# A change to a kernel

A Trainium2 kernel in Tile. Each change is traced through the code before it is run; then its result is given, and at the end why.

## The inputs

From the reference program:

~~~python
kernel_name = 'mk_decoder_postln_d1_seqx_r4_360cb6'
~~~

The reference program's inputs, by name, type and shape:

~~~text
x: float32 [16, 256, 512]
ctx_2048: float32 [16, 256, 512]
mask_Bx1x2048_fk1: float32 [16, 1, 512]
L0_attn_W_in_states: float32 [1024, 512]
L0_attn_W_in_gates: float32 [1024, 512]
L0_attn_conv_w: float32 [1024, 4]
L0_attn_conv_b: float32 [1024]
L0_attn_W_dt: float32 [128, 1024]
L0_attn_W_b: float32 [16, 1024]
L0_attn_W_c: float32 [16, 1024]
L0_attn_W_dtproj: float32 [1024, 128]
L0_attn_b_dtproj: float32 [1024]
L0_attn_A_log: float32 [1024, 16]
L0_attn_D: float32 [1024]
L0_attn_W_out: float32 [512, 1024]
L0_xattn_Wq: float32 [256, 256]
L0_xattn_bq: float32 [256]
L0_xattn_Wk: float32 [256, 256]
L0_xattn_bk: float32 [256]
L0_xattn_Wv: float32 [256, 256]
L0_xattn_bv: float32 [256]
L0_ffn_w_gate_up: float32 [4096, 512]
L0_ffn_w_down: float32 [512, 2048]
~~~

## The kernel

This version passes the check below. Parts that the changes do not touch are left out, as marked.

~~~python
# ... lines 1 to 3 stand in the diff
from concourse import mybir
from concourse.masks import make_identity
from concourse._compat import with_exitstack
F32 = mybir.dt.float32
F32R = mybir.dt.float32r
BF16 = mybir.dt.bfloat16
FP8 = mybir.dt.float8e4
AF = mybir.ActivationFunctionType
ALU = mybir.AluOpType
AX = mybir.AxisListType
PSUM = bass.MemoryType.PSUM
DRAM = bass.MemoryType.DRAM
P = 128
L = 256
H = 512
DI = 1024
NS = 16
NDT = DI // P
NH = 16
HD = 16
F = 2048
G = 2
NEG = 1000000.0
DSC = 0.25
MAGIC = 12582912.0
LN_EPS = 1e-5
Q_EPS = 1e-5
# ... lines 31 to 47 stand in the diff
    nc = tc.nc
    NB = x.shape[0]
    cp = ctx.enter_context(tc.tile_pool(name="const", bufs=1))
    mp = ctx.enter_context(tc.tile_pool(name="mamba", bufs=1))
    ap_ = ctx.enter_context(tc.tile_pool(name="attn", bufs=1))
    ps = ctx.enter_context(tc.tile_pool(name="ps", bufs=1, space=PSUM))
    dr = ctx.enter_context(tc.tile_pool(name="dram", bufs=1, space=DRAM))
    uid = [0]
    def nm(s):
        uid[0] += 1
        return f"{s}_{uid[0]}"
    def after(later, earlier, sync=False):
        k = mybir.DependencyClass.Sync if sync else mybir.DependencyClass.NoSync
        tc.add_manual_dep(later.ins, earlier.ins.name, mybir.DependencyInfo(k, mybir.DependencyReason.DATA), reason="order")
    def const(shape, dt, s):
        return cp.tile(shape, dt, tag=s, name=s)
    def mt(tag, shape, bufs, dt=F32):
        return mp.tile(shape, dt, tag=tag, name=nm(tag), bufs=bufs)
    def at(tag, shape, bufs, dt=F32):
        return ap_.tile(shape, dt, tag=tag, name=nm(tag), bufs=bufs)
    def qk(shape, dt=F32):
# ... lines 69 to 78 stand in the diff
        t, n = BANK[k]
        return ps.tile(shape, F32, tag=t, name=nm(t), bufs=n)
    ident = const([P, P], F32, "ident")
    make_identity(nc, ident)
    dv = const([P, NDT, 23], F32, "dv")
    nc.sync.dma_start(out=dv, in_=dvec)
    cw = const([P, NDT, 5], F32, "cw")
    nc.vector.tensor_scalar(cw, dv[:, :, 0:5], 0.5, None, ALU.mult)
    mhalf = const([P, 2], F32, "mhalf")
    nc.vector.memset(mhalf, -0.5)
    nmag = const([P, 1], F32, "nmag")
# ... lines 90 to 96 stand in the diff
    nc.scalar.activation(al, al, AF.Exp)
    A = const([P, NDT, NB4, NS // NB4], F32, "A")
    for n in range(NB4):
        r = slice(n * DB, (n + 1) * DB)
        src = al[r].rearrange("p t g (n j) -> p (t g) n j", n=NB4)[:, :, n, :]
        nc.vector.tensor_scalar(A[r].rearrange("p t g j -> p (t g) j"), src, -1.0, None, ALU.mult)
    sel = const([P, DB], F32, "sel")
    nc.vector.tensor_reduce(sel, ident.rearrange("p (n d) -> p d n", n=NB4), AX.X, ALU.add)
    dA_t = []
    for i in range(2):
        t = ps.tile([P, 2, L], F32, tag=f"dA{i}", name=f"dA{i}", bufs=1)
        nc.vector.memset(t[:, :, 0:1], 0.0)
        dA_t.append(t)
    dA_i = [0]
    av_t = ps.tile([P, 2, L], F32, tag="av", name="av", bufs=1)
    avl = [None]
    vaug_f = const([P, 4, NH * VW + 16], F32, "vaug")
    nc.gpsimd.memset(vaug_f, 1.0)
    vaug = vaug_f[:, :, : NH * VW].rearrange("p s (h v) -> p s h v", v=VW)
    sq_t = [dr.tile([NH, KROWS, H], F32, tag=f"sq{i}", name=f"sq{i}") for i in range(2)]
# ... lines 117 to 127 stand in the diff
        nc.sync.dma_start(out=msk, in_=mask.rearrange("b o t -> (b o) t"))
        g = qf([NB, H])
        nc.vector.tensor_scalar(g, msk, -1.0, NEG / DSC, ALU.add, ALU.mult)
        for src, rq, rk in ((msk, (0, 1, 2), None), (g, (3, 4, 5), (0, 2, 1))):
            hi = qk([NB, H], F32R)
            nc.scalar.copy(hi, src)
            lo = qk([NB, H], F32R)
            nc.vector.tensor_tensor(lo, src, hi.bitcast(F32), ALU.subtract)
            for r, t in zip(rq, (hi, hi, lo)):
                nc.sync.dma_start(out=mrow_q[r], in_=t.bitcast(F32))
            if rk is not None:
                for r, t in zip(rk, (hi, hi, lo)):
                    nc.sync.dma_start(out=mrow_k[r], in_=t.bitcast(F32))
        o = qk([KROWS, H])
        nc.vector.memset(o, 1.0)
        z = qk([KROWS, H])
# ... lines 144 to 146 left out
        for i in range(2):
            for t_, f_ in ((sq_t[i], z), (sk_t[i], o)):
                for r0, r1 in ((0, 2), (RM + 6, KROWS)):
                    n = r1 - r0
                    nc.sync.dma_start(
                        out=t_[:, r0:r1, :].rearrange("h r t -> r h t"),
                        in_=f_[r0:r1, None, :].broadcast_to([n, NH, H]),
                    )
    gu_q = dr.tile([8, P, 4 * 512], FP8, tag="gu_q", name="gu_q")
    dn_q = dr.tile([4, P, 4 * 512], FP8, tag="dn_q", name="dn_q")
    wsc = const([P, 2], F32, "wsc")
    wiv = const([P, 2], F32, "wiv")
    wst = const([P, 24], F32, "wst")
# ... lines 160 to 166 stand in the diff
        def stat(j):
            w = w_load(j)
            nc.vector.tensor_reduce(wst[:, j : j + 1], w, AX.XY, ALU.add, apply_absolute_value=True)
        def total():
            s2 = at("ws2", [P, 2], 1)
# ... lines 172 to 178 stand in the diff
            nc.vector.tensor_scalar(wsc[:, 1:2], pt[:, 1:2], 1.0 / (F * H), Q_EPS, ALU.mult, ALU.max)
            nc.vector.reciprocal(wiv, wsc)
        def quant(j):
            w = w_load(j)
            c, r = divmod(j, 2)
# ... lines 184 to 190 stand in the diff
        th = [lambda j=j: stat(j) for j in range(24)]
        th.append(total)
        th += [lambda j=j: quant(j) for j in range(24)]
        return th
    def layernorm(r, o):
        st = at("lst", [P, 2, 6], 2)
        mv = at("lmv", [P, 2, 2], 2)
        for i in range(2):
            nc.vector.bn_stats(st[:, i, :], r[:, i, :])
            nc.vector.bn_aggr(mv[:, i, :], st[:, i, :])
        rs = at("lrs", [P, 2], 2)
        nc.gpsimd.tensor_scalar(rs, mv[:, :, 1], LN_EPS, None, ALU.add)
        nc.gpsimd.tensor_tensor(rs, rs, mhalf, ALU.pow)
        nb = at("lnb", [P, 2], 2)
        nc.gpsimd.tensor_tensor(nb, mv[:, :, 0], rs, ALU.mult)
        nc.gpsimd.tensor_scalar(nb, nb, -1.0, None, ALU.mult)
        for i in range(2):
            nc.scalar.activation(o[:, i, :], r[:, i, :], AF.Identity, bias=nb[:, i : i + 1], scale=rs[:, i : i + 1])
    S = [{} for _ in range(NB)]
    def xload(b):
# ... lines 211 to 232 stand in the diff
                for j in (2, 1, 0):
                    s = 3 - j
                    nc.vector.scalar_tensor_tensor(
                        z[:, i, s:], hs[:, i, : L - s], cw[:, d, j : j + 1], z[:, i, s:], ALU.mult, ALU.add
                    )
            if d0 % 4 == 0:
                st["u"][d0 // 4] = mt("u", [P, 4, L], UB)
# ... lines 240 to 322 stand in the diff
            if len(done) < NB4:
                return
            red = mm_ps([P, 512], "E")
            for j in range(NS // NB4):
                for g, (h, _) in enumerate(done):
                    m = nc.tensor.matmul(
                        red[DB * g : DB * g + DB, :L], sel, h[:, j, :], start=j == 0, stop=j == NS // NB4 - 1, tile_position=(0, DB * g)
                    )
                    if j == 0 and g < NB4 - 1:
                        after(m, done[-1][1], True)
            done.clear()
# ... lines 334 to 350 stand in the diff
            if len(pend) > LAG:
# ... lines 352 to 364 stand in the diff
                c = at("ctx", [P, H], 2)
                nc.sync.dma_start(out=c, in_=ctx_in[b, k * P : (k + 1) * P, :])
                st["ctx"].append(c)
            mb = at("mb", [P, H], 1)
            nc.sync.dma_start(out=mb, in_=mask[b].broadcast_to([P, H]))
            st["mb"] = mb
# ... lines 371 to 379 stand in the diff
                nc.sync.dma_start(
                    out=st[dst][:, RM : RM + 6, :],
                    in_=src[:, b, :][None].broadcast_to([NH, 6, H]),
                )
        def split_store(m, p, bcol, dst, slots_hi, slots_lo):
            nc.vector.scalar_tensor_tensor(p, p, bqk_t[:, m, bcol : bcol + 1], st["mb"], ALU.add, ALU.mult)
            hi = qf([P, H], F32R)
# ... lines 387 to 422 stand in the diff
            u = st["u"][d0 // 4][:, d0 % 4 : d0 % 4 + 2, :]
            nc.vector.scalar_tensor_tensor(u, u, 0.5, g, ALU.mult, ALU.mult)
        def outproj_load():
# ... lines 426 to 445 stand in the diff
            for t_, src in ((QS, "sq"), (KS, "sk")):
                nc.sync.dma_start(out=t_, in_=st[src][2 * g : 2 * g + 2].rearrange("h r t -> (h r) t"))
            st[("QS", g)] = (QS, KS)
            st[("mx", g)] = at("mx", [P, G, 4], 3)
        def score(lhs, rhs, j, c):
            rows = slice(KROWS * j, KROWS * (j + 1))
            p = mm_ps([P, 512], "S")
            nc.tensor.matmul(
                p, lhs[rows, c * P : (c + 1) * P].bitcast(F32R), rhs[rows, :].bitcast(F32R), start=True, stop=True
            )
            return p
        def maxima(g):
            QS, KS = st[("QS", g)]
# ... lines 459 to 473 stand in the diff
            for j in range(G):
                if i < NH // G:
                    QS, KS = st[("QS", i)]
                    p = score(QS, KS, j, c)
                    nc.vector.tensor_reduce(st[("mx", i)][:, j, c : c + 1], p, AX.X, ALU.max)
            for j in range(G):
                if g >= 0:
                    QS, KS = st[("QS", g)]
                    p = score(KS, QS, j, c)
                    e = at("pT", [P, G, H], PTB) if j == 0 else e
                    x = nc.scalar.activation(e[:, j, :], p, AF.Exp, scale=DSC)
            if g >= 0:
# ... lines 486 to 488 left out
                for t in range(2):
                    for j in range(G):
                        k = 2 * t + j
                        c0 = (G * g + j) * VW
                        m = nc.tensor.matmul(
                            av[32 * k : 32 * k + 32, :],
                            vaug_f[:, c, c0 : c0 + 32],
                            e[:, j, t * L : (t + 1) * L],
                            start=c == 0,
                            stop=c == 3,
                            tile_position=(0, 32 * k),
                        )
                        if j < G - 1:
                            after(m, x, True)
                        if c == 0 and k == 0 and avl[0] is not None:
                            after(m, avl[0])
                        if c == 0 and k > 0:
                            after(m, first)
                        if k == 0:
# ... lines 508 to 555 stand in the diff
            nc.vector.tensor_reduce(ax, x2, AX.X, ALU.max, apply_absolute_value=True)
            nc.gpsimd.tensor_scalar(ax, ax, Q_EPS, None, ALU.max)
            rx = at("frx", [P, 2], 1)
            nc.vector.reciprocal(rx, ax)
            nc.gpsimd.tensor_scalar(rx, rx, 127.0, None, ALU.mult)
            cc = at("fcc", [P, 2], 2)
            nc.gpsimd.tensor_scalar(cc, ax, wsc[:, 0:1], 1.0 / 127.0, ALU.mult, ALU.mult)
            hc = at("fhc", [P, 2], 2)
            nc.gpsimd.tensor_scalar(hc, cc, 0.5, None, ALU.mult)
# ... lines 565 to 571 stand in the diff
            for k in range(4):
                p = mm_ps([P, 512], "F")
                for t in range(2):
# ... lines 575 to 593 stand in the diff
            for k in range(4):
                nc.tensor.matmul(pb, st["xqT"][:, k, t * P : (t + 1) * P], wb[:, k, :], start=k == 0, stop=k == 3)
            nc.vector.tensor_tensor(hb, hb, pb, ALU.mult)
# ... lines 597 to 603 stand in the diff
            nc.vector.tensor_scalar(am, am, c2, Q_EPS, ALU.mult, ALU.max)
            sh = at("fsh", [P, 1], 1)
            nc.vector.reciprocal(sh, am)
# ... lines 607 to 652 stand in the diff
        k, m = w.shape
        return np.ascontiguousarray(w.reshape(k // P, P, m).transpose(1, 0, 2))
    x = v["x"]
    win = np.concatenate([v["L0_attn_W_in_states"], v["L0_attn_W_in_gates"]], 0)
    wbc = np.concatenate([v["L0_attn_W_b"], v["L0_attn_W_c"]], 0)
    dvec = np.concatenate(
        [
            v["L0_attn_conv_w"],
            v["L0_attn_conv_b"][:, None],
# ... lines 662 to 667 left out
    wqkv = np.concatenate([v["L0_xattn_Wq"], v["L0_xattn_Wk"], v["L0_xattn_Wv"]], 0)
    bqk = np.stack([v["L0_xattn_bq"].reshape(2, P).T, v["L0_xattn_bk"].reshape(2, P).T], 2)
    return [
        ("x", x),
        ("xT", x.transpose(0, 2, 1)),
        ("ctx", v["ctx_2048"]),
        ("mask", v["mask_Bx1x2048_fk1"]),
        ("winT", tile_k(win.T)),
        ("wdtT", tile_k(v["L0_attn_W_dt"].T)),
        ("wbcT", tile_k(wbc.T)),
        ("wdpT", v["L0_attn_W_dtproj"].T),
        ("woutT", tile_k(v["L0_attn_W_out"].T)),
        ("dvec", tile_k(dvec)),
        ("wqkvT", tile_k(wqkv.T)),
        ("bqk", bqk),
        ("bv", v["L0_xattn_bv"][None, :]),
        ("wguT", tile_k(v["L0_ffn_w_gate_up"].T)),
        ("wdnT", tile_k(v["L0_ffn_w_down"].T)),
    ]
def _build(v):
    import numpy as np
    import concourse.bacc as bacc
    nc = bacc.Bacc("TRN2", target_bir_lowering=False, num_devices=1)
    arrays, args = {}, []
    for name, a in _layout(v):
        a = np.ascontiguousarray(a)
        arrays[f"in_{name}"] = a
        args.append(nc.dram_tensor(f"in_{name}", a.shape, mybir.dt.from_np(a.dtype), kind="ExternalInput").ap())
    args.append(nc.dram_tensor("out_0", v["x"].shape, F32, kind="ExternalOutput").ap())
# ... lines 697 to 699 left out
def kernel(**inputs):
    import numpy as np
    from concourse.bass_utils import run_bass_kernel_spmd
    v = {k: np.asarray(a) for k, a in inputs.items()}
# ... lines 704 to 706 left out
~~~

## The check

Each version is built for the chip and then run in the instruction-level simulator with its race detector on. The run must end, and the outputs must be finite and agree with the reference within bounds. A version can fail by a data race, a semaphore race, a deadlock, NaN or inf, wrong values, a read of memory that it has not written, or a refusal by the build. The simulator fills memory that was never written with NaN and refuses most reads of bytes that still belong to an earlier tile. Tile gives a tile its slot at its first write; tiles of one tag take their slots in the order in which the code first writes them, while other ready work may be reordered; a deadlock over slots is found when the kernel is built. The race detector takes semaphore waits and drains, with what follows from them, as order. Queue order serves between TensorE's matmuls and transposes, except in the row-tile case below; on another engine it does not order a compute instruction's write after an earlier compute instruction's read, whatever the distance. It also counts as data races, when nothing orders them, two engines on one PSUM bank and 32-partition quadrant, reads included; two matmuls from different row tiles of one tiling mode into one bank and quadrant; and two Pool instructions in which different Q7 cores both read or both write the same 16 partitions, the cores being counted from each operand's start partition. A wait on an engine's compute instruction covers its earlier compute instructions. Most reads of SBUF or PSUM bytes last written under another tensor's name are refused, padding included.

## Change 1, to the kernel above

~~~diff
--- before.py
+++ after.py
@@ -1,3 +1,4 @@
+import heapq
 from contextlib import ExitStack
 import concourse.bass as bass
 import concourse.tile as tile
@@ -31,17 +32,16 @@
 KROWS = 64
 R0 = 2
 RM = R0 + 3 * HD
-WIN = {'P': (-1.15, -0.888), 'R': (-0.611, -0.455), 'M': (0.0, 0.8), 'T': (0.476, 0.576), 'U': (0.812, 0.912), 'L': (0.991, 1.041), 'K': (0.773, 0.826), 'A': (1.018, 1.938), 'N': (2.099, 2.147), 'F': (2.57, 3.237), 'W': (0.0, 1.0)}
 UB = 4
 BANK = {k: ("mm", 2) for k in "PGOE"} | {k: ("sc", 3) for k in "VXKQSFDW"}
 VW = HD + 1
 NB4 = 4
 DB = P // NB4
-HB = 8
-PTB = 3
-QKB = 10
-F4B = 3
-LAG = 2
+HB = 7
+PTB = 2
+QKB = 8
+LEAD = 0.08
+LAG = 1
 S2 = 2
 @with_exitstack
 def decoder_kernel(ctx, tc, x, xT, ctx_in, mask, winT, wdtT, wbcT, wdpT, woutT, dvec, wqkvT, bqk, bv, wguT, wdnT, out):
@@ -69,10 +69,15 @@
         return ap_.tile(shape, dt, tag="qk", name=nm("qk"), bufs=QKB)
     def qf(shape, dt=F32):
         return ap_.tile(shape, dt, tag="qf", name=nm("qf"), bufs=4)
-    def f4(shape, dt=F32):
-        return ap_.tile(shape, dt, tag="f4", name=nm("f4"), bufs=F4B)
-    def wload(src):
-        w = mp.tile(list(src.shape), F32, tag="wout", name=nm("wout"), bufs=3)
+    heap = []
+    now = [0.0]
+    def at_time(t, f):
+        uid[0] += 1
+        heapq.heappush(heap, (t, uid[0], f))
+    def defer(dt, f):
+        at_time(now[0] + dt, f)
+    def wload(src, tag="wr", bufs=3, dt=F32):
+        w = mp.tile(list(src.shape), dt, tag=tag, name=nm(tag), bufs=bufs)
         nc.sync.dma_start(out=w, in_=src)
         return w
     def mm_ps(shape, k):
@@ -90,7 +95,7 @@
     nc.vector.memset(nmag, -MAGIC)
     pmag = const([P, 1], F32, "pmag")
     nc.vector.memset(pmag, MAGIC)
-    al = mt("h", [P, NDT, NB4, NS], HB)
+    al = mt("s", [P, NDT, NB4, NS], 3)
     for n in range(NB4):
         for g in range(NB4):
             nc.sync.dma_start(out=al[n * DB : (n + 1) * DB, :, g, :], in_=dvec[g * DB : (g + 1) * DB, :, 7:23])
@@ -117,11 +122,9 @@
     sk_t = [dr.tile([NH, KROWS, H], F32, tag=f"sk{i}", name=f"sk{i}") for i in range(2)]
     mrow_q = dr.tile([6, NB, H], F32, tag="mrow_q", name="mrow_q")
     mrow_k = dr.tile([6, NB, H], F32, tag="mrow_k", name="mrow_k")
-    wq = const([P, 2, 256], F32, "wq")
     bqk_t = const([P, 2, 2], F32, "bqk")
     bv_t = const([P, 256], F32, "bvt")
     def setup_mask():
-        nc.sync.dma_start(out=wq, in_=wqkvT[:, :, 0:256])
         nc.sync.dma_start(out=bqk_t, in_=bqk)
         nc.sync.dma_start(out=bv_t, in_=bv.broadcast_to([P, 256]))
         msk = qf([NB, H])
@@ -160,7 +163,7 @@
     def w_load(j):
         c, r = divmod(j, 2)
         src = wguT[:, 2 * r : 2 * r + 2, c * 512 : (c + 1) * 512] if c < 8 else wdnT[:, (c - 8) * 4 + 2 * r : (c - 8) * 4 + 2 * r + 2, :]
-        w = mt("h", [P, 2, 512], HB)
+        w = mt("s", [P, 2, 512], 3)
         nc.sync.dma_start(out=w, in_=src)
         return w
     def setup_w():
@@ -172,7 +175,7 @@
             nc.vector.tensor_reduce(s2[:, 0:1], wst[:, 0:16], AX.X, ALU.add)
             nc.vector.tensor_reduce(s2[:, 1:2], wst[:, 16:24], AX.X, ALU.add)
             pt = mm_ps([P, 512], "W")
-            ones = mt("h", [P, P], HB)
+            ones = mt("s", [P, P], 3)
             nc.vector.memset(ones, 1.0)
             nc.tensor.matmul(pt[:, 0:2], ones, s2, start=True, stop=True)
             nc.vector.tensor_scalar(wsc[:, 0:1], pt[:, 0:1], 1.0 / (2 * F * H), Q_EPS, ALU.mult, ALU.max)
@@ -184,7 +187,7 @@
             k = 0 if c < 8 else 1
             nc.vector.tensor_scalar(w, w, wiv[:, k : k + 1], 1.0, ALU.mult, ALU.min)
             nc.vector.tensor_scalar(w, w, -1.0, MAGIC, ALU.max, ALU.add)
-            q = at("fw", [P, 2, 512], 3, FP8)
+            q = mt("fw", [P, 2, 512], 4, FP8)
             nc.scalar.activation(q, w, AF.Identity, bias=nmag, saturate=False)
             dst = gu_q[c] if c < 8 else dn_q[c - 8]
             nc.sync.dma_start(out=dst[:, r * 1024 : (r + 1) * 1024], in_=q.rearrange("p a b -> p (a b)"))
@@ -211,22 +214,23 @@
         t = mt("xT", [P, 4, L], 2)
         nc.sync.dma_start(out=t, in_=xT[b].rearrange("(k p) l -> p k l", p=P))
         return t
-    def project(ps_t, xt, c0):
+    def win_load(c0):
+        return [wload(winT[:, :, c0 + i * P : c0 + (i + 1) * P], "win", 4) for i in range(2)]
+    def project(ps_t, xt, ws):
         for i in range(2):
-            w = mt("win", [P, 4, P], 3)
-            nc.sync.dma_start(out=w, in_=winT[:, :, c0 + i * P : c0 + (i + 1) * P])
             for k in range(4):
-                nc.tensor.matmul(ps_t[:, i, :], w[:, k, :], xt[:, k, :], start=k == 0, stop=k == 3)
+                nc.tensor.matmul(ps_t[:, i, :], ws[i][:, k, :], xt[:, k, :], start=k == 0, stop=k == 3)
     def prep(b):
         st = S[b]
-        th = []
+        st["u"] = [None, None]
         def load():
             st["xT"] = xload(b)
-            st["u"] = [None, None]
+        def inproj_load(d0):
+            st[("win", d0)] = win_load(d0 * P)
         def inproj(d0):
             hs = mm_ps([P, 2, L], "P")
             z = mt("tmp", [P, 2, L], 2)
-            project(hs, st["xT"], d0 * P)
+            project(hs, st["xT"], st.pop(("win", d0)))
             for i in range(2):
                 d = d0 + i
                 nc.scalar.activation(z[:, i, :], hs[:, i, :], AF.Identity, bias=cw[:, d, 4:5], scale=cw[:, d, 3:4])
@@ -240,83 +244,87 @@
             u = st["u"][d0 // 4][:, d0 % 4 : d0 % 4 + 2, :]
             nc.scalar.activation(hs, z, AF.Tanh)
             nc.vector.scalar_tensor_tensor(u, hs, 1.0, z, ALU.add, ALU.mult)
-        def ts_bc():
+        def ts_load():
+            st["wdt"] = [wload(wdtT[:, d : d + 4, :]) for d in (0, 4)]
+        def bc_load():
+            st["wbc"] = wload(wbcT)
+        def time_step():
             p = mm_ps([P, 512], "P")
             for d in range(NDT):
-                if d % 4 == 0:
-                    wdt = wload(wdtT[:, d : d + 4, :])
-                nc.tensor.matmul(p[:, :L], wdt[:, d % 4, :], st["u"][d // 4][:, d % 4, :], start=d == 0, stop=d == NDT - 1)
+                nc.tensor.matmul(p[:, :L], st["wdt"][d // 4][:, d % 4, :], st["u"][d // 4][:, d % 4, :], start=d == 0, stop=d == NDT - 1)
             ts = mt("ts", [P, L], 1)
             nc.scalar.copy(ts, p[:, :L])
             st["ts"] = ts
-            wbc = wload(wbcT)
+        def bc():
             p2 = mm_ps([P, 512], "P")
             for d in range(NDT):
-                nc.tensor.matmul(p2[:32, :L], wbc[:, d, :], st["u"][d // 4][:, d % 4, :], start=d == 0, stop=d == NDT - 1)
-            bc = mt("tmp", [32, L], 2)
+                nc.tensor.matmul(p2[:32, :L], st["wbc"][:, d, :], st["u"][d // 4][:, d % 4, :], start=d == 0, stop=d == NDT - 1)
+            bc = mt("bc", [32, L], 1)
             nc.scalar.copy(bc, p2[:32, :L])
-            bcd = dr.tile([32, L], F32, tag="bcd", name=nm("bcd"), bufs=2)
-            nc.sync.dma_start(out=bcd, in_=bc)
-            st["bcd"] = bcd
+            st["bcd"] = dr.tile([32, L], F32, tag="bcd", name=nm("bcd"), bufs=2)
+            nc.scalar.dma_start(out=st["bcd"], in_=bc)
         def bcast():
             for k, o in (("B", 0), ("C", NS)):
                 t = mt(k, [P, NS // NB4, L], 2)
                 src = st["bcd"][o : o + NS, :].rearrange("(n j) l -> n (j l)", n=NB4)
                 nc.sync.dma_start(out=t, in_=src[:, None].broadcast_to([NB4, DB, NS // NB4 * L]))
                 st[k] = t
-        def softplus():
-            st["dtd"] = dr.tile([2, NDT, DB, NB4, L], F32, tag="dtd", name=nm("dtd"), bufs=3)
-            xs, es, ls = [], [], []
-            for hf in range(2):
-                X = mt("dt", [P, 4, L], 2)
-                xs.append(X)
-                wdp = wload(wdpT[:, hf * 512 : (hf + 1) * 512])
-                for i2 in range(2):
-                    p = mm_ps([P, 2, L], "P")
-                    for i in range(2):
-                        c = (2 * i2 + i) * P
-                        nc.tensor.matmul(p[:, i, :], wdp[:, c : c + P], st["ts"], start=True, stop=True)
-                    for i in range(2):
-                        d = hf * 4 + 2 * i2 + i
-                        nc.scalar.activation(X[:, 2 * i2 + i, :], p[:, i, :], AF.Identity, bias=dv[:, d, 6:7])
-                e = mt("h", [P, 4, L], HB)
-                es.append(e)
-                nc.scalar.activation(e, X, AF.Abs)
-                nc.scalar.activation(e, e, AF.Exp, scale=-1.0)
-            for hf in range(2):
-                l = mt("h", [P, 4, L], HB)
-                ls.append(l)
-                nc.scalar.activation(l, es[hf], AF.Ln, bias=1.0)
-            for hf in range(2):
-                for i2 in range(2):
-                    s = slice(2 * i2, 2 * i2 + 2)
-                    X, e, l = xs[hf][:, s, :], es[hf][:, s, :], ls[hf][:, s, :]
-                    t = mm_ps([P, 2, L], "P")
-                    nc.scalar.activation(t, e, AF.Identity, bias=1.0)
-                    nc.vector.scalar_tensor_tensor(t, t, 1.0, e, ALU.subtract, ALU.subtract)
-                    nc.vector.scalar_tensor_tensor(t, X, 0.0, t, ALU.max, ALU.subtract)
-                    nc.vector.tensor_tensor(t, t, l, ALU.add)
-                    dtu = mt("dtu", [P, 2, L], 2)
-                    nc.vector.tensor_tensor(dtu, t, st["u"][hf][:, s, :], ALU.mult)
-                    nc.scalar.copy(X, t)
-                    for k, src in ((0, X), (1, dtu)):
-                        for i in range(2):
-                            dst = st["dtd"][k, 4 * hf + 2 * i2 + i].rearrange("c g l -> g c l")
-                            nc.sync.dma_start(out=dst, in_=src[:, i, :])
-        th = [load] + [lambda d=d: inproj(d) for d in range(0, NDT, 2)]
-        return {"P": th, "R": [ts_bc, bcast, softplus]}
+        def dt_load(hf):
+            st[("wdp", hf)] = wload(wdpT[:, hf * 512 : (hf + 1) * 512])
+        def softplus(hf):
+            if hf == 0:
+                st["dtd"] = dr.tile([2, NDT, DB, NB4, L], F32, tag="dtd", name=nm("dtd"), bufs=3)
+            Xf = mt("s", [P, 4, L], 3)
+            wdp = st.pop(("wdp", hf))
+            for i2 in range(2):
+                p = mm_ps([P, 2, L], "P")
+                for i in range(2):
+                    c = (2 * i2 + i) * P
+                    nc.tensor.matmul(p[:, i, :], wdp[:, c : c + P], st["ts"], start=True, stop=True)
+                for i in range(2):
+                    d = hf * 4 + 2 * i2 + i
+                    nc.scalar.activation(Xf[:, 2 * i2 + i, :], p[:, i, :], AF.Identity, bias=dv[:, d, 6:7])
+            ef = mt("s", [P, 4, L], 3)
+            nc.scalar.activation(ef, Xf, AF.Abs)
+            nc.scalar.activation(ef, ef, AF.Exp, scale=-1.0)
+            dst = lambda k, d: st["dtd"][k, d].rearrange("c g l -> g c l")
+            for i2 in range(2):
+                s = slice(2 * i2, 2 * i2 + 2)
+                d = 4 * hf + 2 * i2
+                X, e = Xf[:, s, :], ef[:, s, :]
+                t = mm_ps([P, 2, L], "P")
+                nc.scalar.activation(t, e, AF.Identity, bias=1.0)
+                nc.vector.scalar_tensor_tensor(t, t, 1.0, e, ALU.subtract, ALU.subtract)
+                nc.vector.scalar_tensor_tensor(t, X, 0.0, t, ALU.max, ALU.subtract)
+                nc.scalar.activation(X, e, AF.Ln, bias=1.0)
+                nc.vector.tensor_tensor(t, t, X, ALU.add)
+                nc.vector.tensor_tensor(e, t, st["u"][hf][:, s, :], ALU.mult)
+                nc.scalar.copy(X, t)
+                for i in range(2):
+                    nc.scalar.dma_start(out=dst(0, d + i), in_=X[:, i, :])
+            for d in range(4):
+                nc.sync.dma_start(out=dst(1, 4 * hf + d), in_=ef[:, d, :])
+        for d in range(0, NDT, 2):
+            t = -1.0 + 0.06 * d
+            at_time(b + t - LEAD, lambda d=d: inproj_load(d))
+            at_time(b + t, lambda d=d: inproj(d))
+        at_time(b - 1.0 - LEAD, load)
+        for t, f in (
+            (-0.5 - LEAD, ts_load), (-0.5, time_step), (-0.46 - LEAD, bc_load), (-0.46, bc), (-0.3, bcast),
+            (-0.38 - LEAD, lambda: dt_load(0)), (-0.38, lambda: softplus(0)),
+            (-0.26 - LEAD, lambda: dt_load(1)), (-0.26, lambda: softplus(1)),
+        ):
+            at_time(b + t, f)
     def scan(b):
         st = S[b]
-        th = []
         pend = []
         done = []
-        def fetch(d):
-            st["rep"] = []
+        def fetch(d, g):
             for k, tag in ((0, "dtr"), (1, "dur")):
-                t = mt(tag, [P, NB4, L], 2)
-                src = st["dtd"][k, d].rearrange("c g l -> c (g l)")
-                nc.sync.dma_start(out=t, in_=src[None].broadcast_to([NB4, DB, NB4 * L]))
-                st["rep"].append(t)
+                t = mt(tag, [P, 2, L], 2)
+                src = st["dtd"][k, d, :, g : g + 2, :].rearrange("c g l -> c (g l)")
+                nc.sync.dma_start(out=t, in_=src[None].broadcast_to([NB4, DB, 2 * L]))
+                st[(tag, d, g)] = t
         def tail(job):
             d, hh = job
             done.append((hh, nc.gpsimd.tensor_tensor(hh, hh, st["C"], ALU.mult)))
@@ -334,17 +342,15 @@
             u = st["u"][d // 4][:, d % 4, :]
             nc.vector.scalar_tensor_tensor(u, u, dv[:, d, 5:6], red[:, :L], ALU.mult, ALU.add)
         def unit(d, g):
-            if g == 0:
-                fetch(d)
-            dt, dtu = st["rep"]
+            dt, dtu = (st[(tag, d, g // 2 * 2)][:, g % 2] for tag in ("dtr", "dur"))
             hh = mt("h", [P, NS // NB4, L], HB)
-            nc.gpsimd.tensor_tensor(hh, st["B"], dtu[:, g, None, :].broadcast_to([P, NS // NB4, L]), ALU.mult)
+            nc.gpsimd.tensor_tensor(hh, st["B"], dtu[:, None, :].broadcast_to([P, NS // NB4, L]), ALU.mult)
             for h2 in range(2):
                 t = dA_t[dA_i[0] % 2]
                 dA_i[0] += 1
                 for i in range(2):
                     j = 2 * h2 + i
-                    nc.scalar.activation(t[:, i, 1:], dt[:, g, 1:], AF.Exp, scale=A[:, d, g, j : j + 1])
+                    nc.scalar.activation(t[:, i, 1:], dt[:, 1:], AF.Exp, scale=A[:, d, g, j : j + 1])
                 seg = hh[:, 2 * h2 : 2 * h2 + 2, :].rearrange("p n l -> p (n l)")
                 nc.vector.tensor_tensor_scan(seg, t.rearrange("p n l -> p (n l)"), seg, 0.0, ALU.mult, ALU.add)
             pend.append((d, hh))
@@ -352,13 +358,15 @@
                 tail(pend.pop(0))
         for d in range(NDT):
             for g in range(NB4):
-                th.append(lambda d=d, g=g: unit(d, g))
-        th += [lambda: tail(pend.pop(0))] * LAG
-        return th
+                t = b + (4 * d + g + 0.5) / 32
+                if g % 2 == 0:
+                    at_time(t - 0.05, lambda d=d, g=g: fetch(d, g))
+                at_time(t, lambda d=d, g=g: unit(d, g))
+        for i in range(LAG):
+            at_time(b + (32.5 + i) / 32, lambda: tail(pend.pop(0)))
     def attn(b):
         st = S[b]
         st["sq"], st["sk"] = sq_t[b % 2], sk_t[b % 2]
-        th = []
         def load():
             st["ctx"] = []
             for k in range(2):
@@ -371,9 +379,6 @@
             ms = at("ms", [P, 4], 2)
             nc.sync.dma_start(out=ms, in_=mask[b, 0].rearrange("(k p) -> p k", p=P))
             st["ms"] = ms
-            mr = at("mr", [P, 64], 1)
-            nc.sync.dma_start(out=mr, in_=mask[b, 0].rearrange("(a e) -> a e", a=8)[None].broadcast_to([16, 8, 64]))
-            st["mr"] = mr
             st["so"] = dr.tile([NH, 32, H], F32, tag="so", name=nm("so"), bufs=2)
             st["sr"] = dr.tile([NH, H], F32, tag="sr", name=nm("sr"), bufs=2)
             for dst, src in (("sq", mrow_q), ("sk", mrow_k)):
@@ -387,36 +392,35 @@
             nc.scalar.copy(hi, p)
             lo = qf([P, H], F32R)
             nc.vector.tensor_tensor(lo, p, hi.bitcast(F32), ALU.subtract)
-            for t, slots in ((hi, slots_hi), (lo, slots_lo)):
+            def store(q, t, slots):
                 for s in slots:
-                    nc.sync.dma_start(
-                        out=dst[m * 8 : m * 8 + 8, R0 + s * HD : R0 + (s + 1) * HD, :],
-                        in_=t.bitcast(F32),
-                    )
-        def kproj():
-            wk = wload(wqkvT[:, :, 256:512])
-            for m in range(2):
-                p = mm_ps([P, 512], "K")
+                    q.dma_start(out=dst[m * 8 : m * 8 + 8, R0 + s * HD : R0 + (s + 1) * HD, :], in_=t.bitcast(F32))
+            store(nc.scalar, hi, slots_hi)
+            defer(0.01, lambda: store(nc.sync, lo, slots_lo))
+        def w_qkv(k):
+            st[("wqkv", k)] = wload(wqkvT[:, :, 256 * k : 256 * k + 256])
+        def kproj(m):
+            p = mm_ps([P, 512], "K")
+            for k in range(2):
+                nc.tensor.matmul(p, st[("wqkv", 1)][:, k, m * P : (m + 1) * P], st["ctx"][k], start=k == 0, stop=k == 1)
+            split_store(m, p, 1, st["sk"], (0, 2), (1,))
+        def vproj(s):
+            bvh = bv_t.rearrange("p (h d) -> p h d", h=NH)
+            p = mm_ps([P, 2, 256], "V")
+            for i in range(2):
                 for k in range(2):
-                    nc.tensor.matmul(p, wk[:, k, m * P : (m + 1) * P], st["ctx"][k], start=k == 0, stop=k == 1)
-                split_store(m, p, 1, st["sk"], (0, 2), (1,))
-        def vproj():
-            wv = wload(wqkvT[:, :, 512:768])
-            bvh = bv_t.rearrange("p (h d) -> p h d", h=NH)
-            for s in range(0, 4, 2):
-                p = mm_ps([P, 2, 256], "V")
-                for i in range(2):
-                    for k in range(2):
-                        nc.tensor.matmul(p[:, i, :], st["ctx"][k][:, (s + i) * P : (s + i + 1) * P], wv[:, k, :], start=k == 0, stop=k == 1)
-                for i in range(2):
-                    v = vaug[:, s + i, :, 0:HD]
-                    nc.vector.tensor_tensor(v, p[:, i, :].rearrange("p (h d) -> p h d", h=NH), bvh, ALU.add)
-                    nc.scalar.mul(v, v, st["ms"][:, s + i : s + i + 1])
-        def gate_load():
-            st["xTg"] = xload(b)
+                    nc.tensor.matmul(p[:, i, :], st["ctx"][k][:, (s + i) * P : (s + i + 1) * P], st[("wqkv", 2)][:, k, :], start=k == 0, stop=k == 1)
+            for i in range(2):
+                v = vaug[:, s + i, :, 0:HD]
+                nc.vector.tensor_tensor(v, p[:, i, :].rearrange("p (h d) -> p h d", h=NH), bvh, ALU.add)
+                nc.scalar.mul(v, v, st["ms"][:, s + i : s + i + 1])
+        def gate_load(d0):
+            if d0 == 0:
+                st["xTg"] = xload(b)
+            st[("wing", d0)] = win_load(DI + d0 * P)
         def gated(d0):
             g = mm_ps([P, 2, L], "G")
-            project(g, st["xTg"], DI + d0 * P)
+            project(g, st["xTg"], st.pop(("wing", d0)))
             t = mt("tmp", [P, 2, L], 2)
             nc.scalar.activation(t, g, AF.Tanh, scale=0.5)
             nc.vector.scalar_tensor_tensor(g, t, 1.0, g, ALU.add, ALU.mult)
@@ -426,20 +430,20 @@
             xn = at("xres", [P, 2, H], 3)
             nc.sync.dma_start(out=xn, in_=x[b].rearrange("(k p) h -> p k h", p=P))
             st["x1"] = xn
+        def wout_load(hf):
+            st[("wout", hf)] = [wload(woutT[:, 4 * hf + i, :], "wout", 4) for i in range(4)]
         def outproj(hf, lt):
             p = mm_ps([P, 512], "O")
             for i in range(4):
-                w = wload(woutT[:, 4 * hf + i, :])
-                nc.tensor.matmul(p, st["u"][hf][:, i, lt * P : (lt + 1) * P], w, start=i == 0, stop=i == 3)
+                nc.tensor.matmul(p, st["u"][hf][:, i, lt * P : (lt + 1) * P], st[("wout", hf)][i], start=i == 0, stop=i == 3)
             nc.vector.tensor_tensor(st["x1"][:, lt, :], p, st["x1"][:, lt, :], ALU.add)
         def ln1():
             layernorm(st["x1"], st["x1"])
-        def qproj():
-            for m in range(2):
-                p = mm_ps([P, 512], "Q")
-                for k in range(2):
-                    nc.tensor.matmul(p, wq[:, k, m * P : (m + 1) * P], st["x1"][:, k, :], start=k == 0, stop=k == 1)
-                split_store(m, p, 0, st["sq"], (0, 1), (2,))
+        def qproj(m):
+            p = mm_ps([P, 512], "Q")
+            for k in range(2):
+                nc.tensor.matmul(p, st[("wqkv", 0)][:, k, m * P : (m + 1) * P], st["x1"][:, k, :], start=k == 0, stop=k == 1)
+            split_store(m, p, 0, st["sq"], (0, 1), (2,))
         def fetch(g):
             QS = qk([P, H])
             KS = qk([P, H])
@@ -459,15 +463,17 @@
             mx = st[("mx", g)]
             pt = mm_ps([P, 512], "X")
             nc.tensor.transpose(pt[: G * 4, :P], mx.rearrange("p a b -> p (a b)"), ident)
-            mhl = at("mhl", [G * 4, 2, P], 1, F32R)
+            mhl = at("mhl", [G * 4, 2, P], 2, F32R)
             nc.scalar.mul(mhl[:, 0, :], pt[: G * 4, :P], -1.0)
             nc.vector.scalar_tensor_tensor(
                 mhl[:, 1, :], pt[: G * 4, :P], -1.0, mhl[:, 0, :].bitcast(F32), ALU.mult, ALU.subtract
             )
-            md = dr.tile([G, 2, 4, P], F32, tag="md", name=nm("md"), bufs=4)
-            for j in range(G):
-                nc.sync.dma_start(out=md[j].rearrange("q a t -> a q t"), in_=mhl[4 * j : 4 * j + 4].bitcast(F32))
-            nc.sync.dma_start(out=QS[KROWS - 2 : KROWS + 2], in_=md.rearrange("j q a t -> (j q) (a t)"))
+            def store():
+                for j in range(G):
+                    for q in range(2):
+                        r = KROWS - 2 + 2 * j + q
+                        nc.sync.dma_start(out=QS[r : r + 1, :], in_=mhl[4 * j : 4 * j + 4, q, :].bitcast(F32))
+            defer(0.03, store)
         def step(i, c):
             g = i - S2
             e = None
@@ -508,48 +514,59 @@
                             first = m
                 avl[0] = m
                 if c == 3:
-                    o = qf([P, L])
+                    o = at("o", [P, L], 2)
                     nc.scalar.copy(o, av)
                     for t in range(2):
                         dst = st["so"][G * g : G * g + G, :, t * L : (t + 1) * L]
-                        nc.sync.dma_start(out=dst.rearrange("h r t -> (h r) t"), in_=o[64 * t : 64 * t + 64, :])
-            if c == 3:
-                if i < NH // G:
-                    maxima(i)
-                if i + 1 < NH // G:
-                    fetch(i + 1)
+                        nc.scalar.dma_start(out=dst.rearrange("h r t -> (h r) t"), in_=o[64 * t : 64 * t + 64, :])
+            if c == 3 and i < NH // G:
+                maxima(i)
+            if c == 0 and i + 1 < NH // G:
+                fetch(i + 1)
+        def norm_sums():
+            mr = at("mr", [P, 64], 2)
+            nc.sync.dma_start(out=mr, in_=mask[b, 0].rearrange("(a e) -> a e", a=8)[None].broadcast_to([16, 8, 64]))
+            st["mr"] = mr
+            st["sm"] = at("sm", [P, 64], 1)
+            nc.sync.dma_start(out=st["sm"], in_=st["so"][:, HD, :].rearrange("h (a e) -> h a e", a=8))
+        def norm_scale():
+            rc = at("rc", [P, 64], 1)
+            nc.vector.reciprocal(rc, st["sm"])
+            nc.gpsimd.tensor_tensor(rc, rc, st["mr"], ALU.mult)
+            defer(0.01, lambda: nc.sync.dma_start(out=st["sr"].rearrange("h (a e) -> (h a) e", a=8), in_=rc))
+        def norm_load():
+            st["no"] = []
+            for m in range(2):
+                oc, rb = qf([P, H]), qf([P, H])
+                nc.sync.dma_start(out=oc, in_=st["so"][8 * m : 8 * m + 8, 0:HD, :])
+                nc.sync.dma_start(out=rb, in_=st["sr"][8 * m : 8 * m + 8, :][:, None, :].broadcast_to([8, HD, H]))
+                st["no"].append((oc, rb))
         def norm():
-            so = st["so"]
-            sm = at("sm", [P, 64], 1)
-            nc.sync.dma_start(
-                out=sm, in_=so[:, HD, :].rearrange("h (a e) -> h a e", a=8)
-            )
-            rc = at("rc", [P, 64], 1)
-            nc.vector.reciprocal(rc, sm)
-            nc.vector.tensor_tensor(rc, rc, st["mr"], ALU.mult)
-            nc.sync.dma_start(out=st["sr"].rearrange("h (a e) -> (h a) e", a=8), in_=rc)
             x1 = st["x1"]
-            for m in range(2):
-                oc = qk([P, H])
-                nc.sync.dma_start(out=oc, in_=so[8 * m : 8 * m + 8, 0:HD, :])
-                rb = qk([P, H])
-                nc.sync.dma_start(
-                    out=rb, in_=st["sr"][8 * m : 8 * m + 8, :][:, None, :].broadcast_to([8, HD, H])
-                )
+            for m, (oc, rb) in enumerate(st["no"]):
                 nc.gpsimd.tensor_tensor(oc, oc, rb, ALU.mult)
                 nc.gpsimd.tensor_tensor(x1[:, m, :], oc, x1[:, m, :], ALU.add)
             layernorm(x1, x1)
             st["x2"] = x1
-        def half(hf):
-            return [lambda d=d: gated(d) for d in (4 * hf, 4 * hf + 2)] + [lambda: outproj(hf, 0), lambda: outproj(hf, 1)]
-        t0 = [gate_load, outproj_load] + half(0)
-        t1 = half(1)
-        kq = [load, kproj]
-        th += [vproj, lambda: fetch(0)] + [lambda i=i, c=c: step(i, c) for i in range(NH // G + S2) for c in range(4)]
-        return {"T": t0, "U": t1, "L": [ln1, qproj], "K": kq, "A": th, "N": [norm]}
+        for hf, t in ((0, 0.56), (1, 1.03)):
+            for i in range(2):
+                at_time(b + t + 0.06 * i - LEAD, lambda d=4 * hf + 2 * i: gate_load(d))
+                at_time(b + t + 0.06 * i, lambda d=4 * hf + 2 * i: gated(d))
+                at_time(b + t + 0.12 + 0.06 * i, lambda hf=hf, i=i: outproj(hf, i))
+            at_time(b + t + 0.1 - LEAD, lambda hf=hf: wout_load(hf))
+        for t, f in (
+            (0.5, outproj_load),
+            (0.9 - LEAD, load), (0.9 - LEAD, lambda: w_qkv(1)), (0.9, lambda: kproj(0)), (0.94, lambda: kproj(1)),
+            (1.27, ln1), (1.28 - LEAD, lambda: w_qkv(0)), (1.28, lambda: qproj(0)), (1.3, lambda: qproj(1)),
+            (1.38 - LEAD, lambda: w_qkv(2)), (1.38, lambda: vproj(0)), (1.4, lambda: vproj(2)), (1.36, lambda: fetch(0)),
+            (2.42, norm_sums), (2.48, norm_scale), (2.52, norm_load), (2.58, norm),
+        ):
+            at_time(b + t, f)
+        for i in range(NH // G + S2):
+            for c in range(4):
+                at_time(b + 1.42 + 0.096 * i + 0.024 * c, lambda i=i, c=c: step(i, c))
     def ffn(b):
         st = S[b]
-        th = []
         def quant_in():
             x2 = st["x2"]
             ax = at("fax", [P, 2], 1)
@@ -565,7 +582,7 @@
             c2 = at("fc2", [P, 2], 2)
             nc.gpsimd.tensor_tensor(c2, hc, cc, ALU.mult)
             st["hc"], st["c2"] = hc, c2
-            xq = f4([P, 2, H])
+            xq = mt("s", [P, 2, H], 3)
             for t in range(2):
                 nc.scalar.activation(xq[:, t, :], x2[:, t, :], AF.Identity, bias=pmag, scale=rx[:, t : t + 1])
             xqT = at("xqT", [P, 4, L], 1, BF16)
@@ -575,19 +592,18 @@
                     nc.tensor.transpose(p[:, t * P : (t + 1) * P], xq[:, t, k * P : (k + 1) * P], ident)
                 nc.scalar.activation(xqT[:, k, :], p[:, :L], AF.Identity, bias=nmag)
             st["xqT"] = xqT
+        def up_load(c):
+            st[("wu", c)] = [wload(gu_q[4 * k + c].rearrange("p (a b) -> p a b", a=4), "fw", 4, FP8) for k in range(2)]
         def up(t, c):
-            if c == 0:
-                st["hq"] = [None, None]
+            if c == 0 and t == 0:
+                st["hq"] = [[None, None], [None, None]]
             if c % 2 == 0:
-                st["hq"][c // 2] = f4([P, 2, 512])
-            wa = at("fw", [P, 4, 512], 3, FP8)
-            nc.sync.dma_start(out=wa.rearrange("p a b -> p (a b)"), in_=gu_q[c])
-            wb = at("fw", [P, 4, 512], 3, FP8)
-            nc.sync.dma_start(out=wb.rearrange("p a b -> p (a b)"), in_=gu_q[4 + c])
+                st["hq"][t][c // 2] = at("hq", [P, 2, 512], 4)
+            wa, wb = st[("wu", c)]
             pa = mm_ps([P, 512], "F")
             for k in range(4):
                 nc.tensor.matmul(pa, st["xqT"][:, k, t * P : (t + 1) * P], wa[:, k, :], start=k == 0, stop=k == 3)
-            hb = st["hq"][c // 2][:, c % 2, :]
+            hb = st["hq"][t][c // 2][:, c % 2, :]
             nc.scalar.activation(hb, pa, AF.Tanh, scale=st["hc"][:, t : t + 1])
             nc.vector.scalar_tensor_tensor(hb, hb, 1.0, pa, ALU.add, ALU.mult)
             pb = mm_ps([P, 512], "F")
@@ -597,7 +613,7 @@
         def quant_h(t):
             am2 = at("fam2", [P, 2], 1)
             for q in range(2):
-                nc.vector.tensor_reduce(am2[:, q : q + 1], st["hq"][q], AX.XY, ALU.max, apply_absolute_value=True)
+                nc.vector.tensor_reduce(am2[:, q : q + 1], st["hq"][t][q], AX.XY, ALU.max, apply_absolute_value=True)
             am = at("fam", [P, 1], 1)
             nc.vector.tensor_reduce(am, am2, AX.X, ALU.max)
             c2 = st["c2"][:, t : t + 1]
@@ -607,46 +623,52 @@
             nc.vector.tensor_scalar(sh, sh, c2, 127.0, ALU.mult, ALU.mult)
             od = at("fod", [P, 1], 2)
             nc.vector.tensor_scalar(od, am, wsc[:, 1:2], 1.0 / 127.0, ALU.mult, ALU.mult)
-            st["od"] = od
+            st[("od", t)] = od
             for q in range(2):
-                hb = st["hq"][q]
+                hb = st["hq"][t][q]
                 nc.scalar.activation(hb, hb, AF.Identity, bias=pmag, scale=sh)
-        def down(t):
-            hT = f4([P, 16, P], BF16)
+        def flip(t):
+            hT = mt("s", [P, 16, P], 3, BF16)
             for q in range(4):
                 p = mm_ps([P, 512], "D")
                 for i in range(4):
-                    nc.tensor.transpose(p[:, i * P : (i + 1) * P], st["hq"][q // 2][:, q % 2, i * P : (i + 1) * P], ident)
+                    nc.tensor.transpose(p[:, i * P : (i + 1) * P], st["hq"][t][q // 2][:, q % 2, i * P : (i + 1) * P], ident)
                 nc.scalar.activation(hT[:, 4 * q : 4 * q + 4, :].rearrange("p a b -> p (a b)"), p, AF.Identity, bias=nmag)
+            st[("hT", t)] = hT
+        def down_load():
+            st["wd"] = [wload(dn_q[q].rearrange("p (a b) -> p a b", a=4), "fw", 4, FP8) for q in range(4)]
+        def down(t):
+            hT = st[("hT", t)]
             p = mm_ps([P, 512], "D")
             for q in range(4):
-                w = at("fw", [P, 4, 512], 3, FP8)
-                nc.sync.dma_start(out=w.rearrange("p a b -> p (a b)"), in_=dn_q[q])
                 for i in range(4):
-                    nc.tensor.matmul(p, hT[:, 4 * q + i, :], w[:, i, :], start=q + i == 0, stop=q == 3 and i == 3)
+                    nc.tensor.matmul(p, hT[:, 4 * q + i, :], st["wd"][q][:, i, :], start=q + i == 0, stop=q == 3 and i == 3)
             x2 = st["x2"]
-            nc.vector.scalar_tensor_tensor(x2[:, t, :], p, st["od"], x2[:, t, :], ALU.mult, ALU.add)
+            nc.vector.scalar_tensor_tensor(x2[:, t, :], p, st[("od", t)], x2[:, t, :], ALU.mult, ALU.add)
         def fin():
             layernorm(st["x2"], st["x2"])
-            nc.sync.dma_start(out=out[b].rearrange("(k p) h -> p k h", p=P), in_=st["x2"])
-        th.append(quant_in)
-        for t in range(2):
-            for c in range(4):
-                th.append(lambda t=t, c=c: up(t, c))
-            th += [lambda t=t: quant_h(t), lambda t=t: down(t)]
-        th.append(fin)
-        return th
-    def place(name, b, th):
-        t0, t1 = WIN[name]
-        return [(b + t0 + (t1 - t0) * (k + 0.5) / len(th), f) for k, f in enumerate(th)]
-    seq = [(-0.7, setup_mask)]
+            defer(0.03, lambda: nc.sync.dma_start(out=out[b].rearrange("(k p) h -> p k h", p=P), in_=st["x2"]))
+        for c in range(4):
+            at_time(b + 2.72 + 0.1 * c - LEAD, lambda c=c: up_load(c))
+            for t in range(2):
+                at_time(b + 2.72 + 0.1 * c + 0.05 * t, lambda t=t, c=c: up(t, c))
+        for t, f in (
+            (2.65, quant_in), (3.07, lambda: quant_h(0)), (3.09, down_load), (3.12, lambda: flip(0)), (3.14, lambda: quant_h(1)),
+            (3.2, lambda: down(0)), (3.24, lambda: flip(1)), (3.3, lambda: down(1)), (3.36, fin),
+        ):
+            at_time(b + t, f)
+    at_time(-0.7, setup_mask)
     for b in range(NB):
-        streams = {**prep(b), "M": scan(b), **attn(b), "F": ffn(b)}
-        for name, th in streams.items():
-            seq += place(name, b, th)
-    seq += place("W", 0, setup_w())
-    for _, f in sorted(seq, key=lambda e: e[0]):
-        f()
+        prep(b)
+        scan(b)
+        attn(b)
+        ffn(b)
+    for k, f in enumerate(setup_w()):
+        at_time((k + 0.5) / 49, f)
+    with tc.manual_schedule(engines={mybir.EngineType.SP}):
+        while heap:
+            now[0], _, f = heapq.heappop(heap)
+            f()
 def _layout(v):
     import numpy as np
     def tile_k(w):
~~~

### Trace

1. The hunks in order.
- `heapq` import. `WIN` goes; `HB` 8→7, `PTB` 3→2, `QKB` 10→8, `LAG` 2→1, `LEAD` 0.08 is new.
- `f4` goes; a time heap with `at_time` and `defer`; `wload` takes tag, bufs and dtype (default "wr", 3).
- `al`, `w_load`, `ones` move from "h" to "s" (3); `wq` goes; `q` moves to "fw" in the mamba pool (4).
- `project` takes preloaded "win" tiles (4). `prep` is split into loads and compute; `softplus` runs per half, in place, in "s".
- `scan` fetches two `g` at a time ("dtr"/"dur", `[P, 2, L]`); `tail` is timed.
- `attn`: deferred stores, split loads, `md` dropped in favour of a direct SBUF-to-SBUF store, `o` in its own tag, `norm` in four parts.
- `ffn`: weights loaded once for both `t`, "hq" (4), `hT` and `xq` in "s".
- The driver pops the heap under `tc.manual_schedule(engines={mybir.EngineType.SP})`.

2. Heap order. Is a tuple comparison able to reach the functions? `uid[0] += 1` precedes each push and `nm` only raises the counter, so ids are unique and never tie. Lambdas bind loop values by defaults or constants.

3. Deadlock criterion. SP keeps code order. If every slot's previous tile has all its accessors earlier in the code than the new tile's first write, code order is itself a valid execution, and the earliest unscheduled instruction can always proceed. Each tag is tested against that, with times relative to b.

4. "wr", 3 slots. `ts_load` takes two at -0.58, `bc_load` one at -0.54; `time_step` at -0.5 frees two; `dt_load(0)` at -0.46 takes the first of those. `dt_load(1)` at -0.34 follows the reads at -0.5. `w_qkv(1)` at 0.82 is read to 0.94, `w_qkv(0)` at 1.20 to 1.30, `w_qkv(2)` at 1.30 to 1.40. The next sample's two `ts_load` tiles fall at 1.42 in this clock, after 1.40. No slot is taken before its readers are traced.

5. "win", 4 slots, two per load. Modulo 1: loads at .92, .95, .01, .04, .16, .28, .48, .54, with reads at .00, .03, .09, .12, .24, .36, .56, .62. Load .01 needs the .92 pair, read at .00; load .04 needs the .95 pair, read at .03. Both come in time. "xT" (2): the sample b+2 load at b+0.92 takes the b+1 prep tile, last read at b+0.36; gate loads are likewise clear.

6. "s", 3 slots of 4096 bytes. `Xf` and `ef` die inside one `softplus` call; the last SP stores are in that call. `hT` lives 3.12–3.20 and 3.24–3.30, and no other "s" write falls there. The weight setup writes at 0–1, each tile dying in its own call. Closed.

7. `softplus` in place: `nc.scalar.activation(X, e, AF.Ln, bias=1.0)` overwrites `X` after `max(X, 0)` has read it, and the product then overwrites `e` after Ln. Does the value survive? t = max(X,0) − (1+e−1−e), plus ln(1+e): the old formula. `nc.scalar.copy(X, t)` comes after the add that reads `X`. Each instruction has at most one PSUM input. The dependencies are on ordinary tile accesses.

8. Scan. "h" tiles: four in `done`, one pending, one new, so six of 7. Tile 7 reuses tile 0, read by `red` during unit 4. Fetch n+2 comes at T_n+0.075 while the second unit of n is at T_n+0.031, so two "dtr" slots suffice. The first fetch at b−0.034 follows `softplus(1)` at b−0.26. The last tail at (32.5)/32 ties with the next sample's first unit exactly; the smaller id belongs to the earlier scan, and `pend` is per scan anyway. Tail 15, which finishes d=3, is at 0.516 before `gated(0)` at 0.56; tail 31 is at 1.016 before 1.03.

9. "u", 4 tiles: the b+2 pair is first written at b+1.0 and b+1.24; the readers of the b pair end at 0.74 and 1.21. "B"/"C" come two per two samples. "wout" takes four at 0.58, read to 0.74, and four at 1.05, read to 1.21.

10. "qk", 8 slots. In step i at c=0, `fetch(i + 1)` is called after the scores; live groups are i−2, i−1, i, i+1, which is 8 tiles. The replaced group i−3 was last read at step i−1, c=3. Across samples, the last step is at 1.42+0.864+0.072=2.356, and the next `fetch(0)` is at 2.36. Tight, but closed. `vproj` at 2.38 rewrites `vaug` after that too.

11. Direct maxima store. `mhl` partitions 4j..4j+3, plane q, go to `QS` row 62+2j+q, giving rows 62, 63, 64, 65 for (j,q)=(0,0),(0,1),(1,0),(1,1); the old `(j q) (a t)` order is the same. It is traced 0.03 after `maxima(i)`, past step (i+1,0) at 0.024; the shifted scores of group i start at step i+2. "mhl" has two slots with one new tile per 0.096. Shapes are `[1, 512]` against `[4, 128]`: 512 elements each, and the source stays at dim 0 with runs of 128. The destination stays in one partition, so the partition rule the Trainium skill gives on its DMA page is kept. The builder already matches `[4, 32, 1024]` to `[128, 4, 256]` in `bcast`. A refusal remains possible, but no printed line shows one.

12. "qf", 4 slots. `split_store` takes two; the deferred lo store is at +0.01, with the next call at +0.02 or +0.04. `norm_load` takes all four at 2.52, read at 2.58; no other "qf" write falls in .52–.58. The `sk`/`sq` lo stores end at 0.95 and 1.31, before `fetch(0)` at 1.36. Head and row slots are unchanged.

13. Norm: `so` is finished at 2.356 and read at 2.42; `rc` is stored at 2.49 and read through `sr` at 2.52; `mr` is loaded at 2.42 before `norm_scale` at 2.48. The Pool multiply has SBUF operands over all 128 partitions. "xres" has 3 slots: the output store is at 3.39, and the load that reuses the slot at 3.5.

14. FFN. "fw": up loads at 2.64, 2.74, 2.84, 2.94, each two tiles; chunk c is read to 2.77+0.1c, so the load of c+2 follows. `down_load` at 3.09 takes four after `up(1, 3)` at 3.07. Does `quant_h(0)` at 3.07 run too early? It reads only `hq[0]`, last written at 3.02. `hq[1]` is complete before 3.14. `od` is keyed by t with two slots, and the four "hq" tiles are last read at 3.12 (t=0) and 3.24 (t=1). Up indices 4k+c equal the old c and 4+c. The quantised weights are stored before 1.0, ahead of 2.64.

15. PSUM and space. The "mm" and "sc" PSUM tiles still die within their closures, and the bank tags are untouched: 1+1+1+2+3=8. SBUF: the larger removals are `wq`, "f4", "dt", "dtu", half of "dtr"/"dur", one "h", two "qk" and one "pT", about 46 KiB; the larger additions, "hq", "s", "wr", "o" and single slots elsewhere, come to about 43 KiB. No growth appears.

16. Ordering off SP. New ACT-queue stores (`hi`, `o`, `bcd`, `X`) are followed by reads traced later from the same DRAM tiles, so Tile inserts full completion waits; same-queue order is not relied on. The explicit `after` edges are unchanged, and `done[-1][1]` is still the Pool multiply.

17. No fault was found. The riskiest new access is the `QS` row store; `defer(0.03, store)` places it before the step i+2 scores, and `QKB = 8` holds exactly the four live groups. The remaining doubt is the builder's handling of that store's shapes and of the manual SP schedule. The forecast is a pass.

Verdict before the run: it passes the check (chance of passing: 80 in 100).

### Result

The version passed the check. It also gave the right result on a Trainium2 chip.

## Why change 1 passed

A near version deadlocked:

~~~text
DeadlockException: Deadlock detected!
Tile mr_3118_2498 (needed by I-2499, InstDMACopy from kernel.py::383) is waiting for a slot of tag 'mr' of pool 'attn' (bufs=1); all of that tag's slots are held by mr_2829_1249.
If the tiles on a line above must be live at the same time, raise bufs= for their tag or give some of them another tag.
  line 725, in kernel: nc, arrays = _build(v)
  line 718, in _build: with tile.TileContext(nc, schedule_with_timeline_sim=True) as tc:
~~~

From that version to this one (the hunks that bear on the fault; 9 others are left out):

~~~diff
--- before.py
+++ after.py
@@ -380,7 +380,4 @@
             nc.sync.dma_start(out=ms, in_=mask[b, 0].rearrange("(k p) -> p k", p=P))
             st["ms"] = ms
-            mr = at("mr", [P, 64], 1)
-            nc.sync.dma_start(out=mr, in_=mask[b, 0].rearrange("(a e) -> a e", a=8)[None].broadcast_to([16, 8, 64]))
-            st["mr"] = mr
             st["so"] = dr.tile([NH, 32, H], F32, tag="so", name=nm("so"), bufs=2)
             st["sr"] = dr.tile([NH, H], F32, tag="sr", name=nm("sr"), bufs=2)
@@ -527,4 +525,7 @@
                 fetch(i + 1)
         def norm_sums():
+            mr = at("mr", [P, 64], 2)
+            nc.sync.dma_start(out=mr, in_=mask[b, 0].rearrange("(a e) -> a e", a=8)[None].broadcast_to([16, 8, 64]))
+            st["mr"] = mr
             st["sm"] = at("sm", [P, 64], 1)
             nc.sync.dma_start(out=st["sm"], in_=st["so"][:, HD, :].rearrange("h (a e) -> h a e", a=8))
~~~

The place most likely to break is a one-slot tag on a queue held to code order. The driver runs under `tc.manual_schedule(engines={mybir.EngineType.SP})`.

In the near version `load` wrote `mr` at b+0.82, while its reader, `norm_scale`, runs at b+2.48. The next sample's `mr` load therefore stood in SP order at b+1.82. It needed the one slot that the earlier tile could give up only after `norm_scale`. That step multiplies by `rc`, computed from `st["sm"]`, whose SP load at b+2.42 stands behind the blocked load. The message names the pair: `mr_3118_2498` waits while `mr_2829_1249` holds the slot, bufs=1.

This version writes `mr` in `norm_sums` at 2.42 and reads it at 2.48; the next write is at 3.42. The move alone clears the overlap, so by code order one slot would do (not run), and `at("mr", [P, 64], 2)` is margin.

The kernel before the change had the same overlap: one slot, loaded near 0.8 and read near 2.1. It had no manual schedule, so likely other ready SP work could pass the waiting load.

The rule comes from the message and the check's text: slots are given at first write, and the build finds the cycle.

The trace in hindsight. Step 3's criterion decided it. Step 13 applied it to `mr` ("loaded at 2.42 before `norm_scale` at 2.48") without giving the next write, 3.42. "mb", "ctx" and "ms" were not traced; their readers end by 1.40, before 1.82.

False steps:
- Step 3, "Each tag is tested against that": besides the tags named above, "pT" (cut from 3 slots to 2), "ts", "tmp" and "mx" were not tested either. By code order they close.
- Step 4, "The next sample's two `ts_load` tiles fall at 1.42": sample b+1's fall at 0.42; 1.42 is b+2's. The slots still close.
- Step 8, "so six of 7": `done` reaches four only when the pending tile moves into it, so five are live.
- Step 15, "about 43 KiB": the additions come to 44.25 KiB, still below the 46 KiB removed.

Step 11 left the builder's handling of the `QS` row store open. The passing build settles that and the SP schedule; the chip run also gave right results.

To carry over. When a change pins the SP queue to code order, check for each tag that the previous tile's last reader, and the SP loads that reader depends on, come before the first write that reuses its slot.
